# A change to a kernel

A Trainium2 kernel in raw Bass. Each change is traced through the code before it is run; then its result is given, and at the end why.

## The inputs

From the reference program:

~~~python
kernel_name = 'mk_conv_attn_hybrid_d4_conv_nhwc256_r4_23a715'
~~~

The reference program's inputs, by name, type and shape:

~~~text
x: float32 [4, 16, 16, 64]
L0_conv_wq: float32 [64, 8]
L0_conv_bq: float32 [8]
L0_conv_wk: float32 [64, 8]
L0_conv_bk: float32 [8]
L0_conv_wv: float32 [64, 64]
L0_conv_bv: float32 [64]
L0_conv_wo: float32 [64, 64]
L0_conv_bo: float32 [64]
L1_conv_wq: float32 [64, 64]
L1_conv_bq: float32 [64]
L1_conv_wk: float32 [64, 64]
L1_conv_bk: float32 [64]
L1_conv_wv: float32 [64, 64]
L1_conv_bv: float32 [64]
L1_conv_rpb: float32 [8, 13, 13]
L2_ffn_Wr: float32 [64, 8]
L2_ffn_br: float32 [8]
L2_ffn_W1: float32 [8, 64, 128]
L2_ffn_b1: float32 [8, 128]
L2_ffn_W2: float32 [8, 128, 64]
L2_ffn_b2: float32 [8, 64]
L2_ffn_gamma: float32 [64]
L2_ffn_beta: float32 [64]
L3_attn_att_w: float32 [192]
L3_attn_z_w: float32 [64, 128]
L3_attn_z_b: float32 [64]
L3_attn_r_w: float32 [64, 128]
L3_attn_r_b: float32 [64]
L3_attn_f_w: float32 [64, 128]
L3_attn_f_b: float32 [64]
L3_ffn_gate_w: float32 [64, 8]
L3_ffn_gate_b: float32 [8]
L3_ffn_w1: float32 [8, 64, 256]
L3_ffn_b1: float32 [8, 256]
L3_ffn_w2: float32 [8, 256, 64]
L3_ffn_b2: float32 [8, 64]
~~~

## The kernel

This version passes the check below. Parts that the changes do not touch are left out, as marked.

~~~python
from contextlib import ExitStack
import numpy as np
import concourse.bass as bass
from concourse import mybir
P = 128
B, HW, C = 4, 16, 64
N = HW * HW
TB = N // P
T = B * TB
C1 = C + 1
D0 = C // 8
NH, HD, WIN = 8, 8, 7
# ... lines 13 to 16 left out
GROUP = 32
# ... lines 18 to 26 left out
E2, F2, TOPK = 8, 128, 2
CAP2 = float(-(-B * N * 5 // (4 * E2)))
# ... lines 29 to 36 left out
F32, F32R, BF16, I32, U32 = (mybir.dt.float32, mybir.dt.float32r, mybir.dt.bfloat16,
# ... lines 38 to 40 left out
AX = mybir.AxisListType
def window_start(i):
    return min(max(i - WIN // 2, 0), HW - WIN)
def columns(*pairs):
    at, where = 0, {}
    for name, width in pairs:
        where[name] = slice(at, at + width)
        at += width
    return where, at
# ... lines 50 to 58 stand in the diff
            return ctx.enter_context(nc.sbuf_tensor(name, shape, dt))
        sems = {}
        def sem(name):
            if name not in sems:
                sems[name] = ctx.enter_context(nc.semaphore(name))
            return sems[name]
        bank = [ctx.enter_context(nc.psum_tensor(f"bank{i}", [P, 512], F32)) for i in range(8)]
        qk_parts = nc.dram_tensor("qk_parts", (B - 1, 5, 2 * C, N), BF16, kind="Internal").ap()
        W8 = sb("W8", [D0, 2 * C1])
# ... lines 68 to 70 left out
        onesb = sb("onesb", [P, P], BF16)
# ... lines 72 to 76 left out
        def view(mem, *shape):
            at = taken.get(id(mem), 0)
            size = int(np.prod(shape[1:]))
# ... lines 80 to 84 left out
        def view16(mem, *shape):
            at = taken.get(id(mem), 0)
            size = int(np.prod(shape[1:])) // 2
# ... lines 88 to 98 left out
        ident = Cs[:, CST["ident"]]
        X = sb("X", [P, T, C])
        VX = sb("VX", [P, T, C1])
        XT = sb("XT", [C1, B * N])
# ... lines 103 to 119 left out
        part = view16(half_mem, P, 3, B * N)
# ... lines 121 to 135 left out
        ln_st = {s: sb("ln_st" + s, [P, T, 6]) for s in LN}
        ln_mv = {s: sb("ln_mv" + s, [P, T, 2]) for s in LN}
        ln_ve = {s: sb("ln_ve" + s, [P, T]) for s in LN}
        ln_rs = {s: sb("ln_rs" + s, [P, T]) for s in LN}
        ln_nm = {s: sb("ln_nm" + s, [P, T]) for s in LN}
        ln_nb = {s: sb("ln_nb" + s, [P, T]) for s in LN}
        ON_ACT = [("b", 0), ("u", 1), ("c", 0), ("d", 0)]
        XN = {s: sb("XN" + s, [P, T, C1]) for s in "abc"}
        XF = {s: sb("XF" + s, [C1, B * N]) for s in "ab"}
# ... lines 145 to 151 stand in the diff
        rdenc = sb("rdenc", [P, T])
        X3 = sb("X3", [P, T, C])
        WAs = sb("WAs", [C1, WA_W])
        W2A = view(half_mem, P, E2, C)
        msum = sb("msum", [C, B])
        mean2 = sb("mean2", [C1, B])
        lg = sb("lg", [B, 8, E2])
        col = sb("col", [B, 10])
# ... lines 160 to 165 left out
        W1sel = view(stack_mem, C1, B * TOPK, F2)
        W2sel = view(stack_mem, P, B * TOPK, C)
        chosen = sb("chosen", [P, B * TOPK])
        b2w = sb("b2w", [C, B * TOPK, E2])
# ... lines 170 to 213 left out
        y3 = view(mid_mem, P, T, C)
# ... lines 215 to 223 left out
        def normed(engine, s, b):
            half = b // (B // 2)
            if (s, half) in ON_ACT:
                engine.wait_ge(sem("xn_act"), B // 2 * ON_ACT.index((s, half)) + b % (B // 2) + 1)
            else:
                others = sum((s, h) in ON_ACT for h in range(half))
                engine.wait_ge(sem(s + "_xn"), b + 1 - B // 2 * others)
        X1T_BANK = (0, 5, 6, 7)
        NORM_GROUPS = ((0, 1), (1, 1), (2, 2))
        UP3 = ((bank[3], bank[4]), (bank[5], bank[2]))
        TURN_Y = (bank[6], bank[3], bank[4])
        block = ctx.enter_context(nc.Block())
        o_t = out.rearrange("b (q p) c -> b p q c", p=P)
# ... lines 237 to 245 stand in the diff
                    rows = qk_parts[b - 1, first:first + 3].rearrange("i (d s h) n -> s (i d) (h n)", d=HD, s=2)[side]
                    queue.dma_start(stack[3 * HD * piece:3 * HD * piece + 3 * HD, b - 1, :, :]
                                    .rearrange("r h n -> r (h n)"), rows).then_inc(sem(f"stack_landed{b}"), 16)
        def final(sp):
            for b in range(0, B, 2):
                sp.wait_ge(sem("y6"), b + 2)
                for k in range(2):
                    sp.dma_start(o_t[b + k], Y6[:, TB * (b + k):TB * (b + k) + TB, :]) \
                        .then_inc(sem("out_stored"), 16)
            sp.wait_ge(sem("out_stored"), 16 * B)
        @block.sync
        def _(sp):
            sp.dma_start(XT[:, :], xt).then_inc(sem("xt_landed"), 16)
            sp.dma_start(Cs[:, :], cst).then_inc(sem("cst_landed"), 16)
            sp.dma_start(X[:, :, :], x.rearrange("b (q p) c -> p (b q) c", p=P)).then_inc(sem("x_landed"), 16)
# ... lines 261 to 266 stand in the diff
                load_stack(sp, b)
            sp.wait_ge(sem("x2_done"), B)
            sp.dma_start(W2A[:, :, :], w2a).then_inc(sem("w2a_landed"), 16)
            sp.dma_start(gb[:, :, :], lnw.unsqueeze(0).to_broadcast([P, 2, C])).then_inc(sem("gb_landed"), 16)
            sp.dma_start(W3s[:, :, :], w3).then_inc(sem("w3_landed"), 16)
            sp.dma_start(W2B[:, :, :, :], w2b).then_inc(sem("w2b_landed"), 16)
            final(sp)
        @block.gpsimd
        def _(pool):
# ... lines 276 to 283 left out
            pool.tensor_copy(identb[:, :], ident).then_inc(sem("pool_const"), 1)
            for k, (tile, value) in enumerate([
                    (XN["a"][:, :, C:C1], 1.0), (XN["c"][:, :, C:C1], 1.0), (XF["a"][C:C1, :], 1.0),
                    (XF["b"][C:C1, :], 1.0),
# ... lines 288 to 294 left out
            def group_scale(group):
                first, count = NORM_GROUPS[group]
                c = slice(first, first + count)
# ... lines 298 to 300 left out
                pool.tensor_tensor(gn_nb[:, c], gn_g[:, 3 * first + 2 * count:3 * first + 3 * count], gn_r[:, c],
                                   ALU.mult).then_inc(sem("gn_nb"), 1)
            def low_part(b):
                c = slice(b * N, b * N + N)
                pool.wait_ge(sem("qk_mid"), b)
                pool.tensor_tensor(part[:, 2, c], qkr[:, c], part[:, 1, c], ALU.subtract).then_inc(sem("qk_low"), 1)
            group_scale(0)
            group_scale(1)
            low_part(1)
# ... lines 310 to 316 stand in the diff
            pool.wait_ge(sem("bias_part"), 1)
            pool.tensor_tensor(bias_rest[:, :, :], biasK[:, some_heads, :], bias_part[:, 0, :, :], ALU.subtract) \
                .then_inc(sem("bias_part"), 1)
# ... lines 320 to 325 stand in the diff
                pool.wait_ge(sem("ln_ve"), n + 1)
                pool.tensor_tensor(ln_rs[s][:, t], ln_ve[s][:, t], mhalf[:, t], ALU.pow).then_inc(sem("ln_rs"), 1)
                if (s, half) in ON_ACT:
                    pool.wait_ge(sem("ln_rs"), n + 1)
                    pool.wait_ge(sem("ln_nm"), ON_ACT.index((s, half)) + 1)
                    pool.tensor_tensor(ln_nb[s][:, t], ln_nm[s][:, t], ln_rs[s][:, t], ALU.mult) \
                        .then_inc(sem("ln_nb"), 1)
            for b in range(B):
                rstd("a", b)
# ... lines 335 to 349 left out
            pool.tensor_tensor(SD[:, :, :], ident.unsqueeze(1).to_broadcast([P, T, P]),
                               sid[:, :].unsqueeze(2).to_broadcast([P, T, P]), ALU.mult).then_inc(sem("sd"), 1)
            for h in range(2):
                t = slice(h * T // 2, (h + 1) * T // 2)
                if h == 0:
                    pool.wait_ge(sem("y3"), 1)
                else:
                    pool.wait_ge(sem("y3_a"), T // 2)
                pool.tensor_tensor(Y6[:, t, :], y3[:, t, :], X5[:, t, :], ALU.add).then_inc(sem("sum3"), 1)
        @block.tensor
        def _(pe):
            def keep_warm(n, idle):
                for _ in range(n):
                    pe.matmul(idle[:, :].rearrange("p (k q) -> p k q", k=4), onesb[:, :],
                              onesb[:, :].unsqueeze(1).to_broadcast([P, 4, P]), start=True, stop=True)
            pe.wait_ge(sem("onesb"), 1)
# ... lines 366 to 378 left out
            def transpose_p(b):
                for k in range(TB):
                    for q in range(TB):
                        last = pe.transpose(bank[6 + b % 2][:, k * N + q * P:k * N + q * P + P],
                                            S_P[:, b, q, k * P:k * P + P], ident)
                return last
            def attend(b, values, width):
                for k in range(TB):
                    last = pe.matmul(bank[2 + b % 2][0:width, 0:N], values[:, TB * b + k, 0:width],
                                     S_PT[:, b, k, :], start=(k == 0), stop=(k == TB - 1))
                return last
            pe.wait_ge(sem("xt_landed"), 16)
            pe.wait_ge(sem("scaled"), 1)
            for b in range(B):
                pe.matmul(bank[b][0:C1, 0:N], A0[:, :], XT[:, b * N:b * N + N], start=True, stop=True) \
                    .then_inc(sem("g0_p"), 1)
            def scores0(b):
# ... lines 396 to 398 left out
                scores(b, G0, XT).then_inc(sem("s0"), 1)
            def values0():
                pe.wait_ge(sem("wvo_s"), 1)
                for t in range(T):
                    last = pe.matmul(bank[7][:, t * C:t * C + C], XT[:, t * P:t * P + P], Wvo[:, :],
# ... lines 404 to 428 left out
            def turn_x1(b):
                pe.wait_ge(sem("x1"), b + 1)
                for q in range(TB):
                    last = pe.transpose(bank[X1T_BANK[b]][0:C, q * P:q * P + P], X1[:, TB * b + q, :], ident)
                last.then_inc(sem("x1t_p"), 1)
            def pair(group):
# ... lines 435 to 438 left out
                dst, at = bank[X1T_BANK[first + count - 1]], N + 3 * first
                pe.matmul(dst[0:C, at:at + 2 * count], Cs[0:C1, CST["pair"]],
                          gn_e[:, first:first + count, :].rearrange("c b k -> c (b k)"), start=True, stop=True)
                pe.matmul(dst[0:C, at + 2 * count:at + 3 * count], Cs[0:C, CST["unpair"]],
                          gn_e[0:C, first:first + count, 0], start=True, stop=True).then_inc(sem("gn_pair"), 1)
            def project0():
# ... lines 445 to 447 left out
                pe.matmul(bank[6][:, 0:N], WAs[:, WA["wk1"]], XN1[:, 0:N], start=True, stop=True) \
                    .then_inc(sem("k1_p"), 1)
                pe.matmul(bank[4][:, 0:N], WAs[:, WA["wq1"]], XN1[:, 0:N], start=True, stop=True) \
                    .then_inc(sem("q1_p"), 1)
            def project(b):
# ... lines 453 to 455 left out
                pe.matmul(bank[X1T_BANK[b]][:, N:2 * N], WAs[:, WA["wqk1"]], XN1[:, b * N:b * N + N],
                          start=True, stop=True).then_inc(sem("qk_p"), 1)
            def values1(first, end, to):
                for t in range(first, end):
                    last = pe.matmul(to[:, t * C:t * C + C], XN1[:, t * P:t * P + P], WAs[:, WA["wv1"]],
# ... lines 461 to 480 left out
            def head_rows(h):
                return slice(GROUP * (h % QUAD), GROUP * (h % QUAD) + GROUP)
            def max_bias(n):
# ... lines 484 to 487 left out
                for q in range(TB):
                    pe.matmul(bank[n % 2][:, q * SPAN:q * SPAN + SPAN], identb[:, :],
                              biasQb[:, n % NH, q * SPAN:q * SPAN + SPAN],
                              start=(q == 0), stop=False, skip_group_check=True)
            def max_direct(h, q):
                r = head_rows(h)
                return pe.matmul(bank[h % 2][:, q * SPAN:q * SPAN + SPAN], Q1[r, q * P:q * P + P],
                                 K1[r, h // QUAD, OFF[q]:OFF[q] + SPAN], start=False, stop=(q == TB - 1),
                                 skip_group_check=True)
            def exact_biases(n):
# ... lines 498 to 510 left out
                for k in range(TB):
                    for q in range(TB):
                        lo, hi = max(OFF[k], q * P), min(OFF[k] + SPAN, q * P + P)
                        pe.matmul(bank[2 + n % 2][:, k * SPAN + lo - OFF[k]:k * SPAN + hi - OFF[k]],
                                  nm1[:, b, h, q:q + 1].to_broadcast([P, P]), identb[:, lo - q * P:hi - q * P],
                                  start=(k == 0 and q == 0), stop=False, skip_group_check=True)
                if on_pe(n):
                    for i in range(2):
                        pe.matmul(bank[2 + n % 2][:, 0:TB * SPAN], identr[:, :], bias_part[:, i, PE_HEADS.index(h), :],
                                  start=False, stop=False, skip_group_check=True)
            def exact_direct(h, k):
                r = head_rows(h)
                return pe.matmul(bank[2 + h % 2][:, k * SPAN:k * SPAN + SPAN], K1[r, h // QUAD, k * P:k * P + P],
                                 Q1[r, OFF[k]:OFF[k] + SPAN], start=False, stop=(k == TB - 1),
                                 skip_group_check=True)
# ... lines 526 to 547 left out
            def max_stacked(n):
# ... lines 549 to 552 left out
                for q in range(TB):
                    last = pe.matmul(bank[n % 2][:, q * SPAN:q * SPAN + SPAN], QS[:, b - 1, h, q * P:q * P + P],
                                     KSt[:, b - 1, h, OFF[q]:OFF[q] + SPAN], start=False, stop=(q == TB - 1),
                                     skip_group_check=True)
                last.then_inc(sem("mx1"), 1)
            def exact_stacked(n):
                b, h = divmod(n, NH)
                exact_biases(n)
                for k in range(TB):
                    last = pe.matmul(bank[2 + n % 2][:, k * SPAN:k * SPAN + SPAN], KSt[:, b - 1, h, k * P:k * P + P],
                                     QS[:, b - 1, h, OFF[k]:OFF[k] + SPAN], start=False, stop=(k == TB - 1),
                                     skip_group_check=True)
                last.then_inc(sem("s1"), 1)
            def attend1(quad):
# ... lines 567 to 573 left out
                for k in range(TB):
                    for g in range(QUAD):
                        h = QUAD * half + g
                        last = pe.matmul(bank[4 + b % 2][32 * g:32 * g + VW, c0 + OFF[k]:c0 + OFF[k] + SPAN],
                                         V1[:, TB * b + k, h, :],
                                         P1[:, (b * NH + h) % (2 * QUAD), k * SPAN:k * SPAN + SPAN],
                                         start=(k == 0), stop=(k == TB - 1), skip_group_check=True)
                last.then_inc(sem("av1"), 1)
            def turn1(b):
# ... lines 583 to 587 left out
                for q in range(TB):
                    for g in range(2):
                        j = q * 2 + g
                        last = pe.transpose(bank[6][:, j * P:j * P + P],
                                            CT1[:, b % 2, g * N + q * P:g * N + q * P + P], ident)
# ... lines 593 to 624 left out
            def features(s, b, i):
                normed(pe, s, b)
                for q in range(TB):
                    last = pe.transpose(bank[i][0:C, q * P:q * P + P], XN[s][:, TB * b + q, 0:C], ident)
                last.then_inc(sem(s + "_xf_p"), 1)
            def self_attention_c(lhs, hand_on, warm, middle):
                for i in range(B + 5):
                    keep_warm(warm.get(i, 0), bank[7])
                    if 0 <= i - 2 < B:
                        b = i - 2
                        pe.wait_ge(sem("c_lhs"), b + 1)
                        if b >= 2:
                            pe.wait_ge(sem("att_exp"), 2 * (b - 1))
# ... lines 638 to 645 stand in the diff
                        b = i - 3
                        pe.wait_ge(sem("c_pn"), 2 * b + 2)
                        if b >= 2:
                            pe.wait_ge(sem("att_pt"), b - 1)
                        transpose_p(b).then_inc(sem("att_pt_p"), 1)
                    if 0 <= i - 4 < B:
                        b = i - 4
# ... lines 653 to 659 stand in the diff
                pe.wait_ge(sem("a_exp"), b + 1)
                if b == 0:
                    pe.wait_ge(sem("later_const"), 1)
                if b >= 2:
                    pe.wait_ge(sem("x3"), b - 1)
                for q in range(TB):
                    for k in range(TB):
                        last = pe.matmul(bank[2 + b % 2][:, q * C1:q * C1 + C1], S_PT[:, b, k, q * P:q * P + P],
                                         XN["a"][:, TB * b + k, :], start=(k == 0), stop=(k == TB - 1))
                last.then_inc(sem("a_ct"), 1)
            for i in range(B + 2):
# ... lines 671 to 673 left out
                if i < B:
# ... lines 675 to 678 left out
                    features("a", i, i % 2)
                if 0 <= i - 1 < B:
# ... lines 681 to 686 left out
                    scores(b, XF["a"], XF["a"]).then_inc(sem("a_s"), 1)
# ... lines 688 to 690 left out
            for b in range(B):
                features("b", b, b)
# ... lines 693 to 695 left out
            pe.matmul(bank[4][0:B, 0:E2], mean2[:, :], WAs[:, WA["wr"]], start=True, stop=True) \
# ... lines 697 to 699 left out
            pe.matmul(bank[5][0:B, 0:E2], loads1[:, :], lg[:, 1, :], start=True, stop=True) \
# ... lines 701 to 706 left out
            for i in range(B + 2):
                if i < B:
# ... lines 709 to 712 left out
                    for k in range(TOPK):
                        last = pe.matmul(bank[b][:, k * N:k * N + N], W1sel[:, TOPK * b + k, :],
                                         XF["b"][:, b * N:b * N + N], start=True, stop=True)
# ... lines 716 to 729 left out
                if 0 <= i - 2 < B:
# ... lines 731 to 734 left out
                    for q in range(TB):
                        last = pe.transpose(bank[6 + b % 2][:, q * C:q * C + C], UT[:, b * N + q * P:b * N + q * P + P],
                                            ident[0:C, 0:C])
                    last.then_inc(sem("u_turned"), 1)
            def middle_c(b):
                pe.wait_ge(sem("c_xf"), b + 1)
                if b >= 2:
                    pe.wait_ge(sem("c_lhs"), b - 1)
                pe.matmul(bank[2 + b % 2][0:C1, 0:N], WAs[:, WA["y3"]], XF["c"][:, b * N:b * N + N],
                          start=True, stop=True).then_inc(sem("c_lhs_p"), 1)
# ... lines 745 to 758 stand in the diff
            self_attention_c(LHSc, hand_on_c, WARM["c_steps"], middle_c)
            for i in range(B + 2):
                if i < B:
                    if i < 2:
                        pe.wait_ge(sem("tanh"), 2 * (i + 3))
                    if i == 0:
                        keep_warm(WARM["d_norm"], bank[7])
                    if i == 2:
                        keep_warm(WARM["d_norm_2"], bank[7])
                    features("d", i, i)
                if i >= 2:
                    pe.wait_ge(sem("d_xf"), i - 1)
                    for t in range(TB * (i - 2), TB * (i - 1)):
                        last = pe.matmul(bank[4][:, t * E3:t * E3 + E3], XF["d"][:, t * P:t * P + P],
                                         WAs[:, WA["gate"]], start=True, stop=True)
# ... lines 774 to 778 left out
            last = pe.matmul(bank[5][:, 0:T * E3], prefixb[:, :], flat, start=True, stop=False, skip_group_check=True)
            for back in range(1, T):
                last = pe.matmul(bank[5][:, back * E3:T * E3], onesb[:, :], flat[:, 0:(T - back) * E3],
                                 start=False, stop=(back == T - 1), skip_group_check=True)
# ... lines 783 to 785 left out
            for t in range(T):
                pe.wait_ge(sem("g3"), t + 1)
                if t == 0:
                    pe.wait_ge(sem("xl"), 1)
                for c, (at, width) in enumerate(chunks):
                    last = pe.matmul(bank[c][:, 0:width], XHL[:, t, :, :].rearrange("p k c -> p (k c)"),
                                     G3[:, t % 3, at:at + width], start=(t == 0), stop=(t == T - 1))
                last.then_inc(sem("gathered"), 1)
                if t == 4:
                    pe.wait_ge(sem("onesb"), 2)
# ... lines 796 to 800 left out
            def turn_y(group):
                first, end = GROUPS[group]
                if group == 0:
                    pe.wait_ge(sem("sb"), 2)
                pe.wait_ge(sem("yt"), group + 2)
                for i in range(first, end):
                    last = pe.transpose(TURN_Y[group][:, (i - first) * P:(i - first) * P + P],
                                        YT[:, i * P:i * P + P], ident)
# ... lines 809 to 820 left out
            for q in range(PAIRS + 1):
# ... lines 822 to 836 left out
                if q >= 1:
# ... lines 838 to 846 left out
                    for k in range(2):
                        for r in range(2):
                            last = pe.matmul(bank[f % 2][r * C:r * C + C, 0:CAP3], W2B[:, 2 * f + r, k, :],
                                             H3[:, (2 * f + r) % 4, k, :], start=(k == 0), stop=(k == 1),
                                             skip_group_check=True)
# ... lines 852 to 866 left out
        def _(act):
            act.dma_start(W8[:, :], w8).then_inc(sem("w8_landed"), 16)
            act.dma_start(W0s[:, :], w0).then_inc(sem("w0_landed"), 16)
            act.wait_ge(sem("a0"), 1)
            act.activation(A0[:, :], bank[6][0:C1, 0:C1], ACT.Copy, scale=float(D0) ** -0.5) \
                .then_inc(sem("scaled"), 1)
            for b in range(B):
                act.wait_ge(sem("g0_p"), b + 1)
                act.activation(G0[:, b * N:b * N + N], bank[b][0:C1, 0:N], ACT.Copy).then_inc(sem("g0"), 1)
# ... lines 876 to 881 left out
            def turned_p0(b):
                act.wait_ge(sem("pt0_p"), b + 1)
                act.activation(S_PT[:, b, :, :].rearrange("p k q -> p (k q)"), bank[6 + b % 2][:, :], ACT.Copy) \
# ... lines 885 to 889 left out
            def keys1():
                act.wait_ge(sem("k1_p"), 1)
                for s in range(NH // QUAD):
                    act.activation(K1[:, s, :], bank[6][:, 0:N], ACT.Copy,
                                   scale=Cs[:, CST["half"]][:, s:s + 1]).then_inc(sem("k1"), 1)
            def high_part(b):
                act.wait_ge(sem("qk_p"), b)
                act.activation(part[:, 0, b * N:b * N + N], bank[X1T_BANK[b]][:, N:2 * N], ACT.Copy) \
                    .then_inc(sem("part_high"), 1)
            def values1(first, end, of):
                act.wait_ge(sem("v1_p"), 1 + (first > 0))
                act.activation(V1[:, first:end, :, 0:HD],
                               of[:, first * C:end * C].rearrange("p (t h d) -> p t h d", t=end - first, h=NH),
                               ACT.Copy).then_inc(sem("v1"), 1)
            exp0(0)
            act.wait_ge(sem("vx_p"), 1)
            act.activation(VX[:, :, 0:C], bank[7][:, :].rearrange("p (t c) -> p t c", t=T), ACT.Copy) \
# ... lines 907 to 918 left out
            wq = WAs[:, WA["wqk1"]].rearrange("c (d s h) -> c d s h", d=HD, s=2)[:, :, 0, :]
            act.activation(wq, wq, ACT.Copy, scale=float(HD) ** -0.5).then_inc(sem("scaled"), 1)
            normed0(1)
            for n in range(B * NH + LAG + 2):
# ... lines 923 to 945 left out
                if m >= 0 and m % NH == NH - 1:
# ... lines 947 to 950 left out
                    act.activation(CT1[:, b % 2, :], bank[4 + b % 2][:, :], ACT.Copy).then_inc(sem("ct1"), 1)
            def apply_act(s, src, half):
                act.wait_ge(sem("ln_nb"), ON_ACT.index((s, half)) + 1)
                for t in range(half * T // 2, (half + 1) * T // 2):
                    last = act.activation(XN[s][:, t, 0:C], src[:, t, :], ACT.Identity,
# ... lines 956 to 958 left out
            def attention_act_c(nm, dn, ct, width):
                for i in range(B + 6):
                    if i < B:
                        act.wait_ge(sem("c_xf_p"), i + 1)
                        act.activation(XF["c"][0:C, i * N:i * N + N], bank[i % 2][0:C, 0:N], ACT.Copy) \
                            .then_inc(sem("c_xf"), 1)
                    if 0 <= i - 1 < B:
                        b = i - 1
                        act.wait_ge(sem("c_lhs_p"), b + 1)
                        act.activation(LHSc[:, b * N:b * N + N], bank[2 + b % 2][0:C1, 0:N], ACT.Copy) \
                            .then_inc(sem("c_lhs"), 1)
                    if 0 <= i - 2 < B:
                        b = i - 2
                        act.wait_ge(sem("att_nm"), b + 1)
                        for q in range(TB):
                            t = TB * b + q
# ... lines 975 to 984 stand in the diff
                        act.wait_ge(sem("gates"), b + 1)
                        g = bank[b % 2][:, 0:TB * 3 * C].rearrange("p (q f) -> p q f", q=TB)
                        t = slice(TB * b, TB * b + TB)
                        act.activation(th[:, t, 0:C], g[:, :, 0:C], ACT.Tanh).then_inc(sem("tanh"), 1)
                        act.activation(th[:, t, C:3 * C], g[:, :, C:3 * C], ACT.Tanh, scale=0.5) \
                            .then_inc(sem("tanh"), 1)
            for i in range(B + 1):
                if i < B:
                    act.wait_ge(sem("a_xf_p"), i + 1)
                    act.activation(XF["a"][0:C, i * N:i * N + N], bank[i % 2][0:C, 0:N], ACT.Copy) \
# ... lines 995 to 1001 left out
            for b in range(B):
                act.wait_ge(sem("b_xf_p"), b + 1)
                act.activation(XF["b"][0:C, b * N:b * N + N], bank[b][0:C, 0:N], ACT.Copy, accum_out=msum[:, b:b + 1]) \
                    .then_inc(sem("b_xf"), 1)
            act.wait_ge(sem("r_nm"), 1)
            act.activation(lg[:, 0, :], bank[4][0:B, 0:E2], ACT.Exp, bias=col[:, 0:1], accum_out=col[:, 1:2]) \
# ... lines 1008 to 1020 left out
            for i in range(0, B * TOPK, TOPK):
                e = act.value_load(slot_e[0:1, i:i + 1], min_val=0, max_val=E2 - 1)
                act.activation(W1sel[:, i, :], WAs[:, bass.ds(e * F2, F2)], ACT.Copy).then_inc(sem("sel_a"), 1)
                act.activation(W2sel[:, i, :], w2flat[:, bass.ds(e * C, C)], ACT.Copy, scale=tw[:, i:i + 1]) \
                    .then_inc(sem("sel_a"), 1)
            for b in range(B):
                act.wait_ge(sem("up2"), b + 1)
                act.activation(H2[:, b, :], bank[b][:, :], ACT.Gelu).then_inc(sem("gelu"), 1)
            act.wait_ge(sem("table"), 1)
# ... lines 1030 to 1036 stand in the diff
                act.activation(XF["d"][0:C, b * N:b * N + N], bank[b][0:C, 0:N], ACT.Copy).then_inc(sem("d_xf"), 1)
            for b in range(B):
                normed(act, "d", b)
                act.activation(XHL[:, TB * b:TB * b + TB, 0, :], XN["d"][:, TB * b:TB * b + TB, 0:C], ACT.Copy) \
                    .then_inc(sem("xh"), 1)
            act.wait_ge(sem("d3"), 1)
            act.activation(ex3[:, :, :], d3[:, :, :], ACT.Exp).then_inc(sem("ex3"), 1)
            act.wait_ge(sem("sb_p"), 1)
            for h in range(2):
                act.activation(SB[:, h * 512:h * 512 + 512], bank[6 + h][:, :], ACT.Copy).then_inc(sem("sb"), 1)
            act.wait_ge(sem("gathered"), T)
            for c, at, width in ((0, 0, 512), (2, 1024, 256)):
                act.activation(XB[:, at:at + width], bank[c][:, 0:width], ACT.Copy).then_inc(sem("xb"), 1)
            def y_high(group):
                first, end = GROUPS[group]
                act.wait_ge(sem("y_turned"), group + 1)
                act.activation(YHL[:, 2 * first:2 * end, 0, :],
                               TURN_Y[group][:, 0:(end - first) * P].rearrange("p (j c) -> p j c", c=C), ACT.Copy) \
# ... lines 1055 to 1072 left out
            for k in range(2):
                act.activation(ZT[:, k * 256:k * 256 + 256], bank[6][:, k * 256:k * 256 + 256], ACT.Copy) \
                    .then_inc(sem("zt"), 1)
            act.wait_ge(sem("z_turned"), 2)
            for q in range(T // 2):
                t = T // 2 + q
                act.activation(y3[:, t, :], bank[1][:, q * C:q * C + C], ACT.Copy, scale=gate3[:, t:t + 1]) \
                    .then_inc(sem("y3_a"), 1)
            for h in range(2):
                t = slice(h * T // 2, (h + 1) * T // 2)
                if h == 0:
                    act.wait_ge(sem("y3"), 1)
                else:
                    act.wait_ge(sem("y3_a"), T // 2)
                act.activation(wild3[:, t, :], y3[:, t, :], ACT.Abs, scale=0.0).then_inc(sem("wild3"), 1)
        @block.vector
        def _(dve):
# ... lines 1090 to 1096 left out
            dve.memset(onesb[:, :], 1.0).then_inc(sem("onesb"), 1)
            dve.wait_ge(sem("onesb"), 1)
            dve.tensor_copy(onesf[:, :], onesb[:, :]).then_inc(sem("onesb"), 1)
# ... lines 1100 to 1120 left out
            def group_moments(group):
                first, count = NORM_GROUPS[group]
                t = slice(first, first + count)
# ... lines 1124 to 1129 left out
            def group_variance(group):
                first, count = NORM_GROUPS[group]
                t = slice(first, first + count)
# ... lines 1133 to 1139 left out
            def lower_parts(b):
                c = slice(b * N, b * N + N)
                dve.wait_ge(sem("part_high"), b)
                dve.tensor_tensor(qkr[:, c], bank[X1T_BANK[b]][:, N:2 * N], part[:, 0, c], ALU.subtract) \
                    .then_inc(sem("qk_rest"), 1)
                dve.wait_ge(sem("qk_rest"), b)
                dve.tensor_copy(part[:, 1, c], qkr[:, c]).then_inc(sem("qk_mid"), 1)
# ... lines 1147 to 1159 left out
            dve.tensor_scalar(Q1[:, :], bank[4][:, 0:N], float(HD) ** -0.5, None, ALU.mult).then_inc(sem("q1"), 1)
            group_stats(1)
            group_moments(1)
            def maxima(n):
                dve.wait_ge(sem("mx1"), n + 1)
                dve.tensor_reduce(nm1[:, n // NH, n % NH, :],
                                  bank[n % 2][:, 0:TB * SPAN].rearrange("p (q k) -> p q k", q=TB),
                                  AX.X, ALU.max, negate=True).then_inc(sem("nm1"), 1)
# ... lines 1168 to 1174 stand in the diff
                    .then_inc(sem("u1"), 1)
            def finish1_reciprocal(b):
                dve.wait_ge(sem("turn1"), b + 1)
                v = bank[6][:, :].rearrange("p (j g w) -> p j g w", j=2 * TB, g=4)
                counted(dve.reciprocal(rz1[:, b % 2, :, :], v[:, :, :, HD]))
            def finish1_divide(b):
                v = bank[6][:, :].rearrange("p (j g w) -> p j g w", j=2 * TB, g=4)
                dve.wait_ge(sem("vector_step"), steps[0])
# ... lines 1183 to 1200 left out
            def aggregate(s, k):
                blocks, n = blocks_of(s, k)
                t = slice(blocks[0], blocks[-1] + 1)
# ... lines 1204 to 1208 left out
                dve.tensor_scalar(ln_ve[s][:, t], ln_mv[s][:, t, 1], LN_EPS, None, ALU.add).then_inc(sem("ln_ve"), 1)
# ... lines 1210 to 1215 left out
            def apply(s, src, k):
                blocks, n = blocks_of(s, k)
                dve.wait_ge(sem("ln_mv"), n)
                dve.wait_ge(sem("ln_rs"), n)
                for t in blocks:
                    last = dve.tensor_scalar(XN[s][:, t, 0:C], src[:, t, :], ln_mv[s][:, t, 0:1], ln_rs[s][:, t:t + 1],
                                             ALU.subtract, ALU.mult)
# ... lines 1223 to 1268 left out
            def maxima_c(b):
                dve.wait_ge(sem("att_s"), b + 1)
                t = slice(TB * b, TB * b + TB)
                rows = bank[4 + b % 2][:, :].rearrange("p (q k) -> p q k", q=TB)
                dve.tensor_reduce(nmaxc[:, t], rows, AX.X, ALU.max, negate=True).then_inc(sem("att_nm"), 1)
# ... lines 1274 to 1297 left out
            dve.tensor_reduce(col[:, 0:1], bank[4][0:B, 0:E2], AX.X, ALU.max, negate=True).then_inc(sem("r_nm"), 1)
# ... lines 1299 to 1302 left out
            then(dve.reciprocal(lg[:, 2, :], bank[5][0:B, 0:E2]))
# ... lines 1304 to 1313 left out
            id4 = ident[0:B, 0:B].unsqueeze(2).to_broadcast([B, B, TOPK])
# ... lines 1315 to 1329 left out
            for i in range(1, B * TOPK, TOPK):
                e = dve.value_load(slot_e[0:1, i:i + 1], min_val=0, max_val=E2 - 1)
                dve.tensor_copy(W1sel[:, i, :], WAs[:, bass.ds(e * F2, F2)]).then_inc(sem("sel_v"), 1)
                dve.tensor_scalar(W2sel[:, i, :], w2flat[:, bass.ds(e * C, C)], tw[:, i:i + 1], None, ALU.mult) \
                    .then_inc(sem("sel_v"), 1)
            cube = [C, B * TOPK, E2]
# ... lines 1336 to 1338 left out
            then(dve.tensor_tensor(b2w[:, :, :], b2w[:, :, :], WAs[0:C, WA["b2"]].unsqueeze(1).to_broadcast(cube),
# ... lines 1340 to 1342 left out
            for i in range(B + 1):
# ... lines 1344 to 1350 left out
                if i >= 1:
                    b = i - 1
                    dve.wait_ge(sem("u_turned"), b + 1)
                    dve.tensor_tensor(U[:, TB * b:TB * b + TB, :],
                                      bank[6 + b % 2][:, 0:TB * C].rearrange("p (q c) -> p q c", q=TB),
                                      XN["b"][:, TB * b:TB * b + TB, 0:C], ALU.add).then_inc(sem("u"), 1)
                if i == B - 1:
                    stats("u", U, "u", B // 2, 0)
            def x4_of(half):
                t = slice(half * T // 2, (half + 1) * T // 2)
# ... lines 1361 to 1363 left out
                normed(dve, "u", B // 2 * (half + 1) - 1)
                then(dve.tensor_tensor(un[:, t, :], XN["u"][:, t, 0:C], gb[:, 0, :].unsqueeze(1).to_broadcast(wide),
# ... lines 1366 to 1374 left out
            def x5_of(b):
                t = slice(TB * b, TB * b + TB)
                dve.wait_ge(sem("tanh"), 2 * b + 2)
                dve.scalar_tensor_tensor(out=gm[:, t, 0:C], in0=th[:, t, C:2 * C], scalar=1.0,
                                         in1=XN["c"][:, t, 0:C], op0=ALU.add, op1=ALU.mult)
# ... lines 1380 to 1384 left out
            for i in range(2, B + 5):
# ... lines 1386 to 1391 left out
                if i - 2 < B:
                    b = i - 2
                    dve.wait_ge(sem("att_exp"), 2 * b + 2)
                    then(dve.reciprocal(rdenc[:, TB * b:TB * b + TB], denc[:, TB * b:TB * b + TB]))
# ... lines 1396 to 1409 left out
            dve.tensor_tensor(d3[:, :, :], rows, per_expert(mx3[:, :]), ALU.subtract).then_inc(sem("d3"), 1)
# ... lines 1411 to 1421 left out
            dve.tensor_tensor(XHL[:, :, 1, :], XN["d"][:, :, 0:C], XHL[:, :, 0, :].bitcast(F32), ALU.subtract) \
# ... lines 1423 to 1432 left out
            for t in range(T):
                if t >= 3:
                    dve.wait_ge(sem("gathered"), t - 2)
                dve.tensor_scalar(G3[:, t % 3, :], iota_f[:, :], sid[:, t:t + 1], None, ALU.is_equal) \
                    .then_inc(sem("g3"), 1)
# ... lines 1438 to 1444 left out
            dve.wait_ge(sem("sb"), 2)
# ... lines 1446 to 1451 left out
            def y_low(group):
                first, end = GROUPS[group]
                j = slice(2 * first, 2 * end)
                dve.wait_ge(sem("yh"), group + 1)
                dve.tensor_tensor(YHL[:, j, 1, :], TURN_Y[group][:, 0:(end - first) * P].rearrange("p (j c) -> p j c", c=C),
                                  YHL[:, j, 0, :].bitcast(F32), ALU.subtract).then_inc(sem("yl"), 1)
# ... lines 1458 to 1476 left out
            halves = [slice(h * T // 2, (h + 1) * T // 2) for h in range(2)]
            dve.wait_ge(sem("z_turned"), 1)
            dve.tensor_tensor(y3[:, halves[0], :], bank[0][:, 0:T // 2 * C].rearrange("p (q c) -> p q c", q=T // 2),
                              gate3[:, halves[0]].unsqueeze(2).to_broadcast([P, T // 2, C]), ALU.mult) \
                .then_inc(sem("y3"), 1)
            for h, t in enumerate(halves):
                if h == 0:
                    dve.wait_ge(sem("y3"), 1)
                else:
                    dve.wait_ge(sem("y3_a"), T // 2)
                then(dve.tensor_scalar(top3[:, t, :], y3[:, t, :], 0.0, 1e4, ALU.max, ALU.min))
                then(dve.scalar_tensor_tensor(out=sat3[:, t, :], in0=y3[:, t, :], scalar=0.0, in1=top3[:, t, :],
# ... lines 1489 to 1494 left out
def pack(pairs, where, rows, width):
    a = np.zeros((rows, width), np.float32)
# ... lines 1497 to 1499 left out
def with_bias(w, b):
    return np.concatenate([w, b[None, :]], 0)
def feature_side_head(wq, wk):
    both = [w.reshape(-1, NH, HD).swapaxes(1, 2) for w in (wq, wk)]
    return np.stack(both, 2).reshape(-1, 2 * NH * HD)
def by_row_group(w):
    groups = np.zeros((w.shape[0], QUAD, GROUP // HD, HD), np.float32)
    groups[:, :, 0:NH // QUAD, :] = w.reshape(-1, NH // QUAD, QUAD, HD).swapaxes(1, 2)
    return groups.reshape(-1, P)
def bias_tables(rpb):
    q = np.full((P, NH, TB, SPAN), MASKED, np.float32)
    k = np.full((P, NH, TB, SPAN), MASKED, np.float32)
    start = np.array([window_start(i) for i in range(HW)])
    n = np.arange(N)
# ... lines 1514 to 1516 left out
    full = np.full((NH, N, N), MASKED, np.float32)
    qi, ki = np.nonzero(ok)
# ... lines 1519 to 1522 left out
    return q.reshape(P, NH, TB * SPAN), k.reshape(P, NH, TB * SPAN)
def kernel(**inputs):
    import concourse.bacc as bacc
    from concourse.bass_utils import run_bass_kernel_spmd
    a = {k: np.ascontiguousarray(np.asarray(v)) for k, v in inputs.items()}
    p = np.arange(P)
    pair = np.zeros((C1, C), np.float32)
# ... lines 1530 to 1532 left out
    tile, side = np.divmod(np.arange(TILES)[None], 2)
    s = p[:, None] + P * tile
    cst = pack({
        "ident": np.eye(P, dtype=np.float32),
        "prefix": (p[:, None] <= p[None]).astype(np.float32),
        "pair": pair,
        "unpair": -pair,
        "rev": np.tile(np.arange(E3, 0, -1, dtype=np.float32), (P, T)),
        "first": np.tile(np.arange(E3, dtype=np.float32) * CAP3, (P, T)),
        "expert": np.tile(np.arange(E3, dtype=np.float32), (P, T)),
        "fb1": a["L3_ffn_b1"].reshape(E3, 2, P).transpose(2, 0, 1).reshape(P, E3 * 2),
        "twice": np.tile(np.eye(C, dtype=np.float32), (2, 1)),
        "fb2": a["L3_ffn_b2"].reshape(PAIRS, 2 * C).T,
        "half": (p[:, None] % GROUP // HD == np.arange(2)[None]).astype(np.float32),
        "slot": ((s // CAP3 * 2 + side) * CAP3 + s % CAP3 + 1).astype(np.float32),
    }, CST, P, CST_W)
    w8 = np.concatenate([with_bias(a["L0_conv_wq"], a["L0_conv_bq"]).T,
                         with_bias(a["L0_conv_wk"], a["L0_conv_bk"]).T], 1)
    wvT = np.zeros((C1, C1), np.float32)
    wvT[:C] = with_bias(a["L0_conv_wv"], a["L0_conv_bv"]).T
    wvT[C, C] = 1.0
    w0 = pack({
        "wvT": wvT, "wo": with_bias(a["L0_conv_wo"], a["L0_conv_bo"]),
    }, W0, C1, W0_W)
    bias_q, bias_k = bias_tables(a["L1_conv_rpb"])
    att = a["L3_attn_att_w"]
    y3 = np.zeros((C1, C1), np.float32)
    y3[np.arange(C), np.arange(C)] = att[2 * C:]
    y3[C, :C] = att[C:2 * C]
    y3[:C, C] = att[:C]
    gw = np.concatenate([a["L3_attn_z_w"], a["L3_attn_r_w"], a["L3_attn_f_w"]], 0)
    gbias = np.concatenate([a["L3_attn_z_b"], a["L3_attn_r_b"], a["L3_attn_f_b"]])
    wa = pack({
        "w1": np.concatenate([a["L2_ffn_W1"].transpose(1, 0, 2).reshape(C, E2 * F2),
                              a["L2_ffn_b1"].reshape(1, E2 * F2)]),
# ... lines 1568 to 1575 stand in the diff
        "wqk1": feature_side_head(with_bias(a["L1_conv_wq"].T, a["L1_conv_bq"]),
# ... lines 1577 to 1584 stand in the diff
        "cst": cst, "bias_q": bias_q, "bias_k": bias_k,
        "lnw": np.stack([a["L2_ffn_gamma"], a["L2_ffn_beta"]]),
    }
    arrays = {k: np.ascontiguousarray(v) for k, v in arrays.items()}
    nc = bacc.Bacc("TRN2", target_bir_lowering=False, num_devices=1)
    args = {n: nc.dram_tensor(n, v.shape, F32, kind="ExternalInput").ap() for n, v in arrays.items()}
    args["out"] = nc.dram_tensor("out", (B, N, C), F32, kind="ExternalOutput").ap()
    hybrid_kernel(nc, **args)
    r = run_bass_kernel_spmd(nc, [arrays], core_ids=[0])
    return r.results[0]["out"].reshape(B, HW, HW, C)
~~~

## The check

Each version is built for the chip and then run in the instruction-level simulator with its race detector on. The run must end, and the outputs must be finite and agree with the reference within bounds. A version can fail by a data race, a semaphore race, a deadlock, NaN or inf, wrong values, a read of memory that it has not written, or a refusal by the build. The simulator fills memory that was never written with NaN and refuses most reads of bytes that still belong to an earlier tile.

## Change 1, to the kernel above

~~~diff
--- before.py
+++ after.py
@@ -50,9 +50,9 @@
 CST, CST_W = columns(("ident", P), ("prefix", P), ("pair", C), ("unpair", C), ("rev", T * E3),
                      ("first", T * E3), ("slot", 10), ("expert", T * E3), ("fb1", E3 * 2), ("twice", C), ("fb2", PAIRS), ("half", 2))
 W0, W0_W = columns(("wvT", C1), ("wo", C))
-WA, WA_W = columns(("w1", E2 * F2), ("wr", E2), ("b2", E2), ("y3", C1), ("gx", 3 * C), ("ga", 3 * C),
+WA, WA_W = columns(("w1", E2 * F2), ("wr", E2), ("b2", E2), ("y3", C1),
                    ("gate", E3), ("wq1", P), ("wk1", P), ("wv1", C), ("wqk1", 2 * C))
-def hybrid_kernel(nc, x, xt, w8, w0, wa, w3, w2a, w2b, cst, bias_q, bias_k, lnw, out):
+def hybrid_kernel(nc, x, xt, w8, w0, wa, wg, w3, w2a, w2b, cst, bias_q, bias_k, lnw, out):
     ctx = ExitStack()
     with ctx:
         def sb(name, shape, dt=F32):
@@ -145,7 +145,10 @@
         XN["u"], XN["d"] = XN["a"], XN["b"]
         XF["c"], XF["d"] = XF["a"], XF["b"]
         LHSc = G0
-        CTc = XT
+        XC = sb("XC", [P, B * N])
+        WG = sb("WG", [P, 2, 3 * C])
+        gate_bias = sb("gate_bias", [3 * GROUP, 3 * C], BF16)
+        gate_rest = sb("gate_rest", [3 * GROUP, 3 * C])
         rdena = sb("rdena", [P, T])
         nmaxc = sb("nmaxc", [P, T])
         denc = sb("denc", [P, T])
@@ -237,9 +240,9 @@
         def store_parts(queue, b, parts, at):
             queue.wait_ge(sem("qk_mid" if parts == 2 else "qk_low"), b)
             queue.dma_start(qk_parts[b - 1, at:at + parts].rearrange("i r n -> r i n"),
-                            part[:, 0:parts, b * N:b * N + N]).then_inc(sem(f"parts_stored{b}"), 16)
+                            part[:, 0:parts, b * N:b * N + N]).then_inc(sem("parts_stored"), 16)
         def load_stack(queue, b):
-            queue.wait_ge(sem(f"parts_stored{b}"), 2 * 16)
+            queue.wait_ge(sem("parts_stored"), 2 * 16 * b)
             for piece in range(3):
                 for side, stack in ((0, QS), (1, KSt)):
                     first = side * piece
@@ -261,6 +264,7 @@
             sp.dma_start(biasQ[:, :, :], bias_q).then_inc(sem("biasQ_landed"), 16)
             sp.dma_start(WAs[:, :], wa).then_inc(sem("wa_landed"), 16)
             sp.dma_start(biasK[:, :, :], bias_k).then_inc(sem("biasK_landed"), 16)
+            sp.dma_start(WG[:, :, :], wg).then_inc(sem("biasK_landed"), 16)
             for b in range(1, B):
                 store_parts(sp, b, 2, 3)
                 store_parts(sp, b, 3, 0)
@@ -310,7 +314,7 @@
             group_scale(2)
             for b in range(2, B):
                 low_part(b)
-            pool.wait_ge(sem("biasK_landed"), 16)
+            pool.wait_ge(sem("biasK_landed"), 32)
             pool.wait_ge(sem("pool_const"), 9)
             some_heads = slice(PE_HEADS[0], NH, PE_HEADS[1] - PE_HEADS[0])
             pool.tensor_copy(bias_part[:, 0, :, :], biasK[:, some_heads, :]).then_inc(sem("bias_part"), 1)
@@ -320,6 +324,20 @@
             pool.wait_ge(sem("bias_part"), 2)
             pool.tensor_copy(bias_part[:, 1, :, :], bias_rest[:, :, :]).then_inc(sem("bias_part"), 1)
             pool.tensor_copy(identr[:, :], ident).then_inc(sem("bias_part"), 1)
+            g3 = slice(0, 3 * GROUP)
+            pool.tensor_copy(gate_bias[:, :], WG[g3, 1, :]).then_inc(sem("gate_bias"), 1)
+            pool.wait_ge(sem("gate_bias"), 1)
+            pool.tensor_tensor(gate_rest[:, :], WG[g3, 1, :], gate_bias[:, :], ALU.subtract) \
+                .then_inc(sem("gate_bias"), 1)
+            pool.wait_ge(sem("gate_bias"), 2)
+            for i in range(1, 3):
+                part_i = slice(i * GROUP, i * GROUP + GROUP)
+                pool.tensor_copy(gate_bias[part_i, :], gate_rest[part_i, :]).then_inc(sem("gate_bias"), 1)
+            low = slice(2 * GROUP, 3 * GROUP)
+            pool.wait_ge(sem("gate_bias"), 4)
+            pool.tensor_tensor(gate_bias[low, :], gate_rest[low, :], gate_bias[low, :], ALU.subtract) \
+                .then_inc(sem("gate_bias"), 1)
+            pool.wait_ge(sem("gate_bias"), 5)
             def rstd(s, half=0):
                 n = LN_STEPS.index((s, half * T // 2, T // 2) if s != "a" else (s, TB * half, TB))
                 t = slice(LN_STEPS[n][1], LN_STEPS[n][1] + LN_STEPS[n][2])
@@ -638,8 +656,14 @@
                         scores(b, lhs, XF["c"]).then_inc(sem("att_s"), 1)
                     if i < B:
                         if i >= 2:
-                            pe.wait_ge(sem("c_xf"), i - 1)
-                        features("c", i, i % 2)
+                            pe.wait_ge(sem("c_xc"), i - 1)
+                        normed(pe, "c", i)
+                        for q in range(TB):
+                            for copy in range(2):
+                                last = pe.matmul(bank[i % 2][copy * C:copy * C + C, q * P:q * P + P],
+                                                 XN["c"][:, TB * i + q, 0:C], ident, start=True, stop=True,
+                                                 skip_group_check=True)
+                        last.then_inc(sem("c_xf_p"), 1)
                     if 0 <= i - 1 < B:
                         middle(i - 1)
                     if 0 <= i - 3 < B:
@@ -653,7 +677,7 @@
                         pe.wait_ge(sem("att_pt"), b + 1)
                         if b >= 2:
                             pe.wait_ge(sem("att_ct"), b - 1)
-                        attend(b, XN["c"], C1).then_inc(sem("att_ct_p"), 1)
+                        attend(b, XN["c"], C).then_inc(sem("att_ct_p"), 1)
                     if i >= 5:
                         hand_on(i - 5)
             def attend_a(b):
@@ -745,14 +769,15 @@
             def hand_on_c(b):
                 pe.wait_ge(sem("att_ct"), b + 1)
                 if b == 0:
-                    pe.wait_ge(sem("c_xf"), B)
+                    pe.wait_ge(sem("c_xc"), B)
+                    pe.wait_ge(sem("gate_bias"), 5)
                 if b >= 2:
                     pe.wait_ge(sem("tanh"), 2 * (b - 1))
                 for q in range(TB):
                     c = slice(b * N + q * P, b * N + q * P + P)
                     dst = bank[b % 2][:, q * 3 * C:(q + 1) * 3 * C]
-                    pe.matmul(dst, XF["c"][:, c], WAs[:, WA["gx"]], start=True, stop=False)
-                    last = pe.matmul(dst, CTc[:, c], WAs[:, WA["ga"]], start=False, stop=True)
+                    pe.matmul(dst, XC[:, c], WG[:, 0, :], start=True, stop=False)
+                    last = pe.matmul(dst, onesb[0:3 * GROUP, :], gate_bias[:, :], start=False, stop=True)
                 last.then_inc(sem("gates"), 1)
             keep_warm(WARM["c_norm"], bank[0])
             pe.wait_ge(sem("gelu"), B)
@@ -975,10 +1000,13 @@
                             act.activation(S_P[:, b, q, :], bank[4 + b % 2][:, q * N:q * N + N], ACT.Exp,
                                            bias=nm[:, t:t + 1], scale=1.0,
                                            accum_out=dn[:, t:t + 1]).then_inc(sem("att_exp"), 1)
+                    if i < B:
+                        act.activation(XC[C:2 * C, i * N:i * N + N], bank[i % 2][C:2 * C, 0:N], ACT.Copy) \
+                            .then_inc(sem("c_xc"), 1)
                     if 0 <= i - 4 < B:
                         b = i - 4
                         act.wait_ge(sem("att_ct_p"), b + 1)
-                        act.activation(ct[:, b * N:b * N + N], bank[2 + b % 2][0:width, 0:N], ACT.Copy) \
+                        act.activation(ct[0:width, b * N:b * N + N], bank[2 + b % 2][0:width, 0:N], ACT.Copy) \
                             .then_inc(sem("att_ct"), 1)
                     if 0 <= i - 5 < B:
                         b = i - 5
@@ -1030,7 +1058,7 @@
             act.activation(table[:, :], mhalf[0:1, 0:1], ACT.Exp)
             apply_act("u", U, 1)
             apply_act("c", X4, 0)
-            attention_act_c(nmaxc, denc, CTc, C1)
+            attention_act_c(nmaxc, denc, XC, C)
             apply_act("d", X5, 0)
             for b in range(B):
                 act.wait_ge(sem("d_xf_p"), b + 1)
@@ -1168,7 +1196,7 @@
             def biased(n):
                 dve.wait_ge(sem("s1"), n + 1)
                 if n == 0:
-                    dve.wait_ge(sem("biasK_landed"), 16)
+                    dve.wait_ge(sem("biasK_landed"), 32)
                 if n >= 3:
                     dve.wait_ge(sem("p1"), n - 2)
                 dve.tensor_tensor(U1[:, n % 3, :], bank[2 + n % 2][:, 0:TB * SPAN], biasK[:, n % NH, :], ALU.add) \
@@ -1568,8 +1596,6 @@
         "wr": with_bias(a["L2_ffn_Wr"], a["L2_ffn_br"]),
         "b2": a["L2_ffn_b2"].T,
         "y3": y3,
-        "gx": with_bias(gw[:, :C].T, gbias),
-        "ga": gw[:, C:].T,
         "gate": with_bias(a["L3_ffn_gate_w"], a["L3_ffn_gate_b"]),
         "wq1": by_row_group(with_bias(a["L1_conv_wq"].T, a["L1_conv_bq"])),
         "wk1": by_row_group(with_bias(a["L1_conv_wk"].T, a["L1_conv_bk"])),
@@ -1577,8 +1603,11 @@
                                   with_bias(a["L1_conv_wk"].T, a["L1_conv_bk"])),
         "wv1": with_bias(a["L1_conv_wv"].T, a["L1_conv_bv"]),
     }, WA, C1, WA_W)
+    wg = np.zeros((P, 2, 3 * C), np.float32)
+    wg[:C, 0], wg[C:, 0] = gw[:, C:].T, gw[:, :C].T
+    wg[0:3 * GROUP:GROUP, 1] = gbias
     arrays = {
-        "x": a["x"].reshape(B, N, C), "xt": with_bias(a["x"].reshape(B * N, C).T, np.ones(B * N, np.float32)), "w8": w8, "w0": w0, "wa": wa,
+        "x": a["x"].reshape(B, N, C), "xt": with_bias(a["x"].reshape(B * N, C).T, np.ones(B * N, np.float32)), "w8": w8, "w0": w0, "wa": wa, "wg": wg,
         "w3": np.tile(a["L3_ffn_w1"].transpose(1, 0, 2), (2, 1, 1)),
         "w2a": a["L2_ffn_W2"].transpose(1, 0, 2),
         "w2b": a["L3_ffn_w2"].reshape(E3, 2, P, C).transpose(2, 0, 1, 3),
~~~

### Trace

1. Hunks, in order.
- `WA` loses `gx`, `ga`; new input `wg`.
- `CTc = XT` replaced by `XC` [128, 1024], `WG` [128, 2, 192], `gate_bias` [96, 192] bf16, `gate_rest` [96, 192] fp32.
- `store_parts`/`load_stack`: `parts_stored{b}` becomes one `parts_stored`, wait `2 * 16 * b`.
- SP: `WG` load on `biasK_landed`.
- Pool: `biasK_landed` wait 16 to 32.
- Pool: bias split into `gate_bias`, semaphore `gate_bias` to 5.
- PE: `features("c")` replaced by two matmuls per q into `bank[i % 2]`, partitions 0:64 and 64:128; wait on `c_xc`.
- PE: `attend` width `C1` to `C`.
- PE `hand_on_c`: waits `c_xc` B and `gate_bias` 5; operands `XC`, `WG[:, 0, :]`, `onesb[0:96]`, `gate_bias`.
- ACT: copy to `XC[C:2C]`, increments `c_xc`.
- ACT: `ct[0:width, ...]`.
- ACT call with `XC, C`.
- DVE: `biasK_landed` wait 32.
- Host: `wg` packed, `gx`/`ga` dropped.

2. `parts_stored`. The SP loop is `store_parts(sp, b, 2, 3)`, `store_parts(sp, b, 3, 0)`, `load_stack(sp, b)` for b = 1, 2, 3; `load_stack(sp, b)` stands at loop indentation in the printed kernel. Can the wait for b be met by another batch's increments? The Trainium skill, "DMA: Bandwidth & Descriptors", warns that DMAs in flight on one semaphore can fill each other's count, and that the wait is done on the issuing sequencer before dispatch.
- b=1: two stores issued, then wait ≥ 32. Only these two DMAs exist, total 32, so 32 means both landed.
- b=2: its stores are issued after SP passed the wait at 32, so the value is exactly 32 at issue. Two stores bring it to 64; wait ≥ 64.
- b=3: issued after the wait at 64; final 96 = 2·16·3.
Each wait equals the sum of everything issued so far, and each later increment comes from a DMA issued behind the earlier wait on the same queue. The line `queue.wait_ge(sem("parts_stored"), 2 * 16 * b)` closes it. The printed calls all pass `sp`; a call from another queue is not among the printed lines.

3. `biasK_landed`. Two DMAs now add 16 each. A wait left at 16 could be met by either. The two printed waits, Pool and `biased(0)` on DVE, both move to 32, the full total. PE reads `WG[:, 0, :]` after `gate_bias` ≥ 5, which Pool raises only after its wait at 32. PE's `exact_biases` uses `bias_part`, not `biasK`; its waits are in lines left out.

4. Pool bias split, semaphore values.
- Copy `gate_bias[0:96] <- WG[0:96, 1]`: 1. Wait 1.
- `gate_rest = WG - gate_bias` (all operands start at partition 0): 2. Wait 2.
- Copies on 32:64 and 64:96: 3, 4. They overwrite bytes the subtract read; the wait at 2 orders that. The two copies touch disjoint partitions.
- Wait 4, in-place subtract on 64:96 with both inputs starting at 64: 5. Wait 5.
Waits are at 1, 2, 4, 5; the value 3 is never waited on. All operands are SBUF, legal for Pool, and each core keeps to its own partitions.
Values: `wg[0:96:32, 1] = gbias`, so rows 0, 32, 64 hold b. Row 0 keeps hi = bf16(b). Row 32 gets mid = bf16(b − hi). Row 64 gets bf16(rest − mid). Other rows are 0 from `np.zeros`. The ones matmul sums hi + mid + low ≈ b, replacing the bias row of `gx`.

5. Does the new Pool block delay `rstd` into a cycle? It waits only on its own semaphore and on a DMA issued ahead of the store loop. No cycle arises.

6. PE feature matmuls. `lhsT = XN["c"][:, t, 0:64]` is [128, 64], `rhs = ident` [128, 128]; out = lhsT.T @ I = [64, 128], the transpose, both fp32. Output starts at partition 0 or 64, a column tile position. Each has `start=True, stop=True`; the Trainium skill, "PSUM — Partial Sum Buffer", states that first_mm clears bits and not data, so q=1 leaves q=0's columns 0:128 readable. Both copies use the same row tile and different quadrants. `normed(pe, "c", i)` is kept, and `c_xf_p` is still raised once per i. An fp32 matmul on an identity is a plain product; `scores` and `middle_c` already feed fp32 operands.

7. ACT order. In step i: wait `c_xf_p` ≥ i+1, copy to `XF["c"]` (`c_xf`), LHS copy, exps for i−2, then the new copy of `bank[i % 2][64:128, 0:256]` (`c_xc` = i+1). The read is covered by the earlier wait on the same queue. Input and output both start at partition 64.
Bank reuse: PE at i=2 waits `c_xc` ≥ 1 before rewriting bank 0; at i=3, ≥ 2 before bank 1. Is the earlier `XF` copy of that bank also done? The replaced wait was `c_xf` ≥ i−1; `middle_c(i-2)` in PE step i−1 waits `c_xf` ≥ i−1 explicitly, so that read is closed too.

8. Deadlock between PE and ACT? `c_xc` = i+1 now lies behind the exps of b = i−2.
- ACT steps 0, 1 have no exps; `c_xc` 1 needs `c_xf_p` 1; `c_xc` 2 needs `c_xf_p` 2 and `c_lhs_p` 1 (PE step 1). PE needs them in steps 2 and 3.
- `c_xc` 3 needs `att_nm` 1, from `att_s` 1 (PE step 2). `c_xc` 4 needs `c_lhs_p` 3 (PE step 3's `middle(2)`) and `att_nm` 2 (`att_s` 2, PE step 3).
- PE needs 4 only at `hand_on_c(0)`, step 5.
Every ACT wait points to an earlier or equal PE step whose own waits are met. DVE's `maxima_c` ordering is unchanged.

9. `XC` written before read. Rows 0:64, columns of b: ACT copy from `bank[2 + b % 2][0:64]`, which `attend(..., C)` writes on exactly 64 partitions; `att_ct` ≥ b+1 guards the read. Rows 64:128: `c_xc` ≥ 4 at b=0 covers all batches. The two writers use disjoint partitions. Host rows agree: `wg[:C, 0] = gw[:, C:].T` (old `ga`, context) against rows 0:64; `wg[C:, 0] = gw[:, :C].T` (old `gx`) against rows 64:128. Old `ga` had no bias row, so dropping the 65th context row loses nothing.

10. `hand_on_c` PSUM. b=0 writes bank 0, columns 0:192 and 192:384, all 128 partitions. Last readers of banks 0 and 1 are the `c_xf` and `c_xc` copies of i=2, 3; `c_xc` ≥ 4 covers the latter, and `middle_c(3)` waited `c_xf` ≥ 4 in step 4. Per q, the first matmul sets bits over [128, 192] and the second (lhsT [96, 128] bf16, rhs [96, 192] bf16, both from partition 0) adds; the group closes before the next q's start. An fp32 and a bf16 matmul in one group already occur in `max_bias`-style accumulation and both write fp32 to PSUM; on mixing them the Trainium skill does not say more. K=128 and K=96 both begin at row tile 0.

11. Space. Added per partition: 4096 + 1536 + 384 + 768 = 6784 bytes; `WAs` shrinks by 384·4 = 1536; net 5248. The total cannot be formed from the printed lines.

12. Weighing. No fault is found on the printed lines. The riskiest item is the shared `parts_stored`, closed because each wait asks for the full sum and later stores are issued behind it on SP. Next is the rewrite of `bank[i % 2]`, closed by `pe.wait_ge(sem("c_xc"), i - 1)` with `middle_c`'s wait. The remaining doubt is the detector's view of the shared DMA semaphores and SBUF room. The forecast is a pass.

Verdict before the run: it passes the check (chance of passing: 66 in 100).

### Result

The version passed the check. It also gave the right result on a Trainium2 chip.

## Why change 1 passed

A near version failed with a data race:

~~~text
RaceCondition: Serialization hazard (Pool instruction with Q7 core 0 reading SBUF partitions 64-79 then Pool instruction with Q7 core 4 reading SBUF partitions 64-79): the earlier instruction is Pool instruction #40 and engine Pool is only synchronized with Pool instructions through #39 when the current instruction issues; two Q7 cores both reading, or both writing, the same 16 SBUF partitions at the same time can corrupt data and hang the Pool engine (seen on trn2 hardware). Make the Pool engine wait for the earlier instruction's completion before it issues the current one.
Earlier instruction:
[cut]
~~~

From that version to this one:

~~~diff
--- before.py
+++ after.py
@@ -338,4 +338,5 @@
             pool.tensor_tensor(gate_bias[low, :], gate_rest[low, :], gate_bias[low, :], ALU.subtract) \
                 .then_inc(sem("gate_bias"), 1)
+            pool.wait_ge(sem("gate_bias"), 5)
             def rstd(s, half=0):
                 n = LN_STEPS.index((s, half * T // 2, T // 2) if s != "a" else (s, TB * half, TB))
~~~

The new Pool block ends with an instruction whose operands start at partition 64: `pool.tensor_tensor(gate_bias[low, :], gate_rest[low, :], gate_bias[low, :], ALU.subtract)`, with `low` = 64:96. Q7 cores are counted from the operand's start partition, so core 0 serves partitions 64-79 there. The next Pool compute is in `rstd("a", 0)`: `pool.tensor_tensor(ln_rs[s][:, t], ln_ve[s][:, t], mhalf[:, t], ALU.pow)` starts at partition 0, where core 4 serves 64-79.

The rule comes from the message: two cores both reading, or both writing, the same 16 partitions at once can corrupt data and hang Pool on trn2, so the later instruction must wait for the earlier one's completion. The tensors need not be shared. The Trainium skill, "GPSIMD Engine Reference", states that consecutive Pool instructions are no barrier between cores.

`pool.wait_ge(sem("gate_bias"), 5)` supplies that wait. Without it, `rstd` waits only on `ln_ve`, raised by DVE. The near version failed with core 0 then core 4 reading 64-79, synchronized through #39. The message's instruction text is cut, but the code fixes the pair: the wait at 4 covers both copies, so the subtract is the one start-64 reader left unwaited (#40), and the `pow` is the next Pool compute instruction after it.

Inside the block, the wait at 2 precedes the offset copies, the copies cover 32:64 and 64:96, and the wait at 4 separates the second copy from the subtract.

The trace in hindsight. The forecast was right, but the real risk was missed: no step gave a reason for the last wait. Step 4 lists "Wait 5" and says "each core keeps to its own partitions", which is false: with operands starting at 64, core 0 serves 64-79, which core 4 serves in a start-0 instruction. Step 5 looked at `rstd` only for a cycle. Step 12 ranked `parts_stored` riskiest; its counts 32, 64, 96 in step 2 are right. Steps 3 and 8 rested partly on left-out lines (PE's bias waits, DVE's order). The pass settles SBUF room, the shared DMA semaphores and the mixed fp32/bf16 group; the chip run gave the right result.

To carry over. When a change adds a Pool compute instruction whose operands start at a partition other than 0, map cores to partitions from that start, and check that each earlier or later Pool instruction, not only the adjacent ones, in which a different core also reads, or also writes, the same 16 partitions is separated by a completion wait or an explicit drain, even on unrelated tensors.
